# A change to a kernel

A Trainium2 kernel in raw Bass. Each change is traced through the code before it is run; then its result is given, and at the end why.

## The inputs

From the reference program:

~~~python
kernel_name = 'mk_seq_preln_d2_jaxref_r8_b5bab5'
~~~

The reference program's inputs, by name, type and shape:

~~~text
L0_attn_seq: float32 [2, 1024, 128]
L0_attn_ln_g: float32 [128]
L0_attn_ln_b: float32 [128]
L0_attn_in_proj_w: float32 [512, 128]
L0_attn_conv_w: float32 [256, 4]
L0_attn_conv_b: float32 [256]
L0_attn_x_proj_w: float32 [40, 256]
L0_attn_dt_proj_w: float32 [256, 8]
L0_attn_dt_proj_b: float32 [256]
L0_attn_A_log: float32 [256, 16]
L0_attn_D: float32 [256]
L0_attn_out_proj_w: float32 [128, 256]
L0_attn_res_scale: float32 []
L0_ffn_gate_W: float32 [128, 8]
L0_ffn_gate_b: float32 [8]
L0_ffn_W1: float32 [8, 128, 256]
L0_ffn_b1: float32 [8, 256]
L0_ffn_W2: float32 [8, 256, 128]
L0_ffn_b2: float32 [8, 128]
L0_ffn_ln_gamma: float32 [128]
L0_ffn_ln_beta: float32 [128]
L1_attn_Wq: float32 [6, 128, 128]
L1_attn_Wk: float32 [6, 128, 128]
L1_attn_bq: float32 [6, 128]
L1_attn_bk: float32 [6, 128]
L1_attn_ln1_w: float32 [6, 128]
L1_attn_ln1_b: float32 [6, 128]
L1_attn_ln2_w: float32 [6, 128]
L1_attn_ln2_b: float32 [6, 128]
L1_attn_ln3_w: float32 [6, 128]
L1_attn_ln3_b: float32 [6, 128]
L1_attn_W1: float32 [6, 512, 128]
L1_attn_b1: float32 [6, 512]
L1_attn_W2: float32 [6, 128, 512]
L1_attn_b2: float32 [6, 128]
L1_ffn_w_gate: float32 [352, 128]
L1_ffn_w_up: float32 [352, 128]
L1_ffn_w_down: float32 [128, 352]
~~~

## The kernel

This version passes the check below. Parts that the changes do not touch are left out, as marked.

~~~python
from contextlib import ExitStack
import concourse.bass as bass
from concourse import mybir
F32 = mybir.dt.float32
BF16 = mybir.dt.bfloat16
ALU = mybir.AluOpType
ACT = mybir.ActivationFunctionType
AX = mybir.AxisListType
T, D, NT = 2048, 128, 16
B, L, RT = 2, 1024, 8
NL, NHEAD, DH = 6, 16, 8
EPS = 1e-5
ISD = float(1.0 / (8.0 ** 0.5))
# ... lines 14 to 20 stand in the diff
                15: "z0", 16: "z1", 17: "xpbc xpdt", 20: "btp dtp0", 21: "dtp1", 28: "utp0", 29: "utp1"},
         "ACT": {6: "xt", 17: "silu0 silu1 silu2 silu3", 20: "hi dr", 22: "mid bt", 23: "abs0", 24: "abs1 exp", 27: "ln",
                 30: "ut0 ut1"},
         "DVE": {-4: "bn", -3: "var", 0: "xn", 18: "rest", 20: "low", 22: "one", 25: "sum"},
         "POOL": {-3: "pow", 3: "res", 26: "u0", 27: "u1"}}
DONE = {"PE": {14: "outp"}, "ACT": {}, "DVE": {2: "y2", 4: "yz0", 5: "yz1", 14: "x1"}, "POOL": {}}
GATES0 = {"PE": {106: "etr", 108: "egate", 116: "eot"},
          "ACT": {108: "etr", 113: "eexp", 120: "eot"},
          "DVE": {100: "bn0", 103: "n0", 109: "gl", 112: "top"},
          "POOL": {100: "pow0"}}
def side(engine, p):
    out = []
    for k in range(CHUNKS):
        out += [(k, x) for x in DONE[engine].get(p - 32 * (k + 1), "").split()]
        if k:
            out += [(k, x) for x in READY[engine].get(p - 32 * (k - 1), "").split()]
# ... lines 37 to 45 left out
def spare_banks():
    order = in_order("PE", 0) + [x for p in range(-4, CSTEPS + 32) for x in side("PE", p)]
    uses = [(k, x) for k, x in order if x in SPARE]
    table = {}
    for m, (k, x) in enumerate(uses):
        wait = None
# ... lines 52 to 55 left out
        table[x, k] = (6 + m % 2, wait)
    return table
FIRST, SECOND, UNITS = (0, 8, 32, 40), (16, 24, 48, 56), 64
# ... lines 59 to 76 left out
def norms():
    order = [(0, 0)] + [(int(x[2]), j) for p in range(UNITS + 20) for j, x in beside("DVE", p) if x[:2] == "bn"]
# ... lines 79 to 85 left out
def seventh_bank():
    table, last = {}, None
    for p in range(UNITS + 20):
        for j, x in beside("PE", p):
            if x in EXPERTS:
                table[x, j] = last
                name, per, add = EXPERTS[x]
                last = (name, per * j + add)
    return table
TILES = NL * B * RT
BLOCKS = 2 * TILES
PAIRS = BLOCKS * 4
N = 2 * PAIRS
HALF_N = TILES // 4
BLOCK_DUE = {"PE": {},
             "ACT": {(3, "b"): "evac"},
             "DVE": {(5, "m"): "turn"},
             "POOL": {(3, "f"): "rel0 rel1"}}
TILE_DUE = {"PE": {(5, "h"): "attend0 attend1", (6, "g"): "attend2 attend3"},
            "ACT": {},
            "DVE": {(7, "m"): "add1 bn0"},
            "POOL": {}}
HALF_DUE = {"PE": {(17, "h"): "h2t", (18, "h"): "ff1_00 ff1_01", (19, "g"): "ff1_10 ff1_11",
# ... lines 109 to 111 left out
            "ACT": {(18, "b"): "h2c", (19, "b"): "re0", (20, "a"): "re1", (21, "b"): "re2", (24, "a"): "re3",
                (40, "a"): "pjc", (41, "b"): "pjo0", (42, "a"): "pjo1"},
            "DVE": {(11, "e"): "bn10 bn11", (12, "m"): "bn12 bn13", (29, "e"): "add2", (30, "e"): "bn20 bn21 bn22",
                (31, "m"): "bn23"},
            "POOL": {(7, "f"): "pv0", (8, "f"): "pw0", (9, "f"): "ln00 ln01 ln02 ln03 ln04 ln05 ln06",
# ... lines 117 to 126 stand in the diff
        for p in HALF_DUE[engine].get((step - 32 * half - 31, place), "").split():
# ... lines 128 to 135 stand in the diff
        for p in TILE_DUE[engine].get((step - 8 * tile - 7, place), "").split():
            out.append((tile, p))
    for block in range(max(0, step // 4 - 2), min(BLOCKS, step // 4 + 1)):
        for p in BLOCK_DUE[engine].get((step - 4 * block - 3, place), "").split():
            out.append((block, p))
    return out
EMPTIED = {"attend0": ("add1", 1, 1), "h2t": ("h2c", 1, 1), "ff1_00": ("relu", 4, 1), "ff1_10": ("relu", 4, 2),
           "ff1_20": ("relu", 4, 3), "ff1_30": ("relu", 4, 4), "ff2_0": ("add2", 1, 1), "pjt": ("pjc", 1, 5),
           "pjq00": ("pjo", 2, 9), "pjq10": ("pjo", 2, 10)}
def emptied_before():
    table, last = {}, None
    pieces = [(j - 4, x) for u in range(UNITS + 20) for j, x in beside("PE", u)]
    for n, p in pieces + [x for q in range(STEPS) for place in "gh" for x in due("PE", q, place)]:
        if p in EMPTIED:
            table[p, n] = last
            name, per, add = EMPTIED[p]
            last = (name, per * n + add)
# ... lines 153 to 159 left out
class Chain:
    def __init__(self, e, sem):
        self.e, self.sem, self.n = e, sem, 0
    def then(self, inst):
        inst.then_inc(self.sem, 1)
        self.n += 1
        self.e.wait_ge(self.sem, self.n)
def build(nc, io):
    ctx = ExitStack()
    with ctx:
        s = Sems(nc, ctx)
        V, A_, G, PE_ = nc.vector, nc.scalar, nc.gpsimd, nc.tensor
        def sbuf(c, name, shape, dt=F32):
            return c.enter_context(nc.sbuf_tensor(name, shape, dt))
        bank = [ctx.enter_context(nc.psum_tensor(f"bank{i}", [128, 1024], F32)) for i in range(4)]
        def pb(i):
            return bank[i // 2][:, (i % 2) * 512:(i % 2) * 512 + 512]
        X = sbuf(ctx, "X", [128, NT, D])
        ident = sbuf(ctx, "ident", [128, 128])
        tiny = sbuf(ctx, "tiny", [128, 16])
        mhalf = sbuf(ctx, "mhalf", [128, 16])
# ... lines 181 to 213 left out
        BANKS = spare_banks()
        def ln_mem(c, tag, n):
            return [sbuf(c, tag + "_st", [128, n, 6]), sbuf(c, tag + "_mv", [128, n, 2]),
                    *[sbuf(c, tag + x, [128, n]) for x in ("_va", "_rs", "_nb")]]
        LN = {}
        pa.close()
        pk, pn, pm = ExitStack(), ExitStack(), ExitStack()
        QS = sbuf(pk, "QS", [128, 2, NHEAD, 512], BF16)
        KS = sbuf(pk, "KS", [128, 2, NHEAD, L], BF16)
        H = sbuf(pn, "H", [128, 3, RT, 129])
# ... lines 224 to 239 left out
        R = sbuf(pm, "R", [128, NT, D])
        RTr = sbuf(pm, "RTr", [128, T])
        OT = sbuf(pm, "OT", [16, 512])
        EN = [ln_mem(pm, f"en{i}", NT) for i in range(3)]
# ... lines 244 to 257 left out
        ZA = sbuf(pt, "ZA", [128, 2, 4, 128])
        HB = sbuf(pt, "HB", [128, 4, 128])
# ... lines 260 to 267 left out
        spare = QS[:, 0, :, :].rearrange("p h t -> p (h t)").bitcast(F32)
        wg, wd = spare[:, 0:768].rearrange("p (n d) -> p n d", n=6), spare[:, 768:1120]
        wT, wdT = spare[:, 1120:1888].rearrange("p (n d) -> p n d", n=2), spare[:, 1888:2272].rearrange("p (n d) -> p n d", n=3)
        wa_, wc_, ws_, wr_ = spare[:, 2272:3040], spare[:, 3040:3808], spare[:, 3808:3856], spare[:, 3856:3904]
        wo = {"wqk": 0, "w1": 256, "w2": 768, "ln": 1280, "bqk": 1280 + 896, "b1": 1280 + 898}
        pt.close()
        pn.close()
        def rel_of(r0):
# ... lines 276 to 295 stand in the diff
        def next_h(half):
            l, b, hf, u = unit(half)
            return H[:, (u + 2) % 3, 4 * hf:4 * hf + 4, 0:128]
        def w_(name, a=0, n=None):
# ... lines 300 to 307 stand in the diff
            return pb(BANKS[p, j][0]) if scan else pb(6)
        def toks(k):
            return slice(k * CH, k * CH + CH)
        def side_pe(e, k, p):
            o = None
            if (p, k) in BANKS:
                at, wait = BANKS[p, k]
                o = pb(at)
# ... lines 316 to 318 left out
            if p == "trx":
                e.wait_ge(s["xn"], 5 * k + 4)
                for t in range(4):
                    inst = PE_.transpose(o[:, t * 128:t * 128 + 128], XNA[:, t, :], ident[:, :])
                inst.then_inc(s["trx"], 1)
            elif p[:4] == "conv":
                c, j = divmod(int(p[4]), 4)
                o = pb(BANKS[f"conv{4 * c}", k][0])
                if c + j == 0:
                    e.wait_ge(s["xt"], k + 1)
                    e.wait_ge(s["wx"], 4)
                    e.wait_ge(s["mhalf"], 2)
# ... lines 331 to 333 left out
            elif p[0] == "z":
                c = int(p[1])
                PE_.matmul(o, w_("in_proj", 256 + c * 128, 128), XT[:, b, 3 + h * CH:3 + h * CH + CH], start=True, stop=True).then_inc(s["zproj"], 1)
# ... lines 337 to 367 left out
        def scan_pe(e):
# ... lines 369 to 382 left out
            def spread(g):
                k, st_ = divmod(g, 16)
# ... lines 385 to 407 left out
        def fence_pe(e, k):
            e.wait_ge(s["fence_act"], k)
            e.wait_ge(s["fence_dve"], k)
            e.wait_ge(s["fence_pool"], k)
            PE_.matmul(bank[3][0:1, 1023:1024], ident[:, 0:1], ident[:, 0:1], start=True, stop=True).then_inc(s["fence_pe"], 1)
            e.wait_ge(s["fence_pe"], k)
# ... lines 414 to 519 left out
        def attention_pe(e):
            e.wait_ge(s["mask"], 4)
            def scores(x):
                group, hq = divmod(x, 4)
                half, r0 = group // 16, group % 16 * 32
# ... lines 525 to 530 left out
                if x >= 3:
                    e.wait_ge(s["exp"], x - 2)
# ... lines 533 to 537 left out
            def weigh(x):
# ... lines 539 to 541 left out
                if x % 8 == 0 and block:
                    e.wait_ge(s["evac"], block)
                for k in range(4):
                    inst = PE_.matmul(pb(6)[32 * k:32 * k + 32, 256 * grp:256 * grp + 256], dg[:, x // 2 % 3, x % 2, :],
# ... lines 546 to 549 left out
            for q in range(STEPS):
                old = 0 <= q - 2 < PAIRS
                if 2 * q + 3 < N:
                    scores(2 * q + 3)
                for n, p in due("PE", q, "g"):
                    post_pe(e, n, p)
                if old:
# ... lines 557 to 632 stand in the diff
            if p == "xt":
                e.wait_ge(s["trx"], k + 1)
                A_.activation(XT[:, b, 3 + h * CH:3 + h * CH + CH], pb(BANKS["trx", k][0]), ACT.Identity, bias=c_("ln_b"),
                              scale=c_("ln_g")).then_inc(s["xt"], 1)
            elif p[:4] == "silu":
                c = int(p[4]) % 2
                if int(p[4]) < 2:
                    e.wait_ge(s["conv"], 2 * k + c + 1)
                    A_.activation(XS[:, c, toks(k)], pb(BANKS[f"conv{4 * c}", k][0]), ACT.Silu, bias=c_("conv_b", c, 1)).then_inc(s["silu"], 1)
                else:
                    e.wait_ge(s["zproj"], 2 * k + c + 1)
                    A_.activation(Z[:, c, toks(k)], pb(BANKS[f"z{c}", k][0]), ACT.Silu).then_inc(s["silu"], 1)
            elif p == "hi":
                e.wait_ge(s["xproj"], 2 * k + 1)
                A_.activation(BC3[0:96, toks(k)], pb(BANKS["xpbc", k][0])[0:96, :], ACT.Copy).then_inc(s["bc_hi"], 1)
            elif p == "dr":
# ... lines 649 to 651 left out
                A_.activation(DR[:, :], pb(BANKS["xpdt", k][0])[0:8, :], ACT.Copy).then_inc(s["dr"], 1)
            elif p == "mid":
# ... lines 654 to 656 left out
                A_.activation(MB[:, :], rest[:, :], ACT.Copy).then_inc(s["bc_mid"], 1)
            elif p == "bt":
                e.wait_ge(s["btp"], k + 1)
                A_.activation(BT[:, par, :, :], pb(BANKS["btp", k][0])[:, 0:64].rearrange("p (t n) -> p t n", t=4), ACT.Copy).then_inc(s["bt"], 1)
            elif p[:3] == "abs":
# ... lines 662 to 667 left out
                A_.activation(E1[:, c, :], o, ACT.Abs, bias=c_("dt_b", c, 1)).then_inc(s["dt_abs"], 1)
            elif p == "exp":
                e.wait_ge(s["dt_abs"], 2 * k + 2)
                A_.activation(E1[:, :, :], E1[:, :, :], ACT.Exp, scale=-1.0).then_inc(s["dt_exp"], 1)
            elif p == "ln":
                e.wait_ge(s["dt_one"], k + 1)
                A_.activation(E2[:, :, :], E2[:, :, :], ACT.Ln).then_inc(s["dt_ln"], 1)
# ... lines 675 to 679 left out
        def scan_act(e):
# ... lines 681 to 686 left out
            for p in range(-4, CSTEPS + 32):
                if 0 <= p < CSTEPS:
                    g, c = divmod(p, 2)
                    k, st_ = divmod(g, 16)
# ... lines 691 to 707 left out
        def fence_act(e, k):
            A_.activation(tiny[0:1, 1:2], tiny[0:1, 0:1], ACT.Copy).then_inc(s["fence_act"], 1)
            e.wait_ge(s["fence_act"], k)
            e.wait_ge(s["fence_pe"], k)
# ... lines 712 to 746 left out
        def post_act(e, n, p):
# ... lines 748 to 754 left out
            elif p == "h2c":
                e.wait_ge(s["h2t"], n + 1)
                A_.activation(hT[:, :], o, ACT.Copy).then_inc(s["h2c"], 1)
            elif p[:2] == "re":
                fc = int(p[2])
                e.wait_ge(s["ff1"], 8 * n + 2 * fc + 2)
                if fc == 0:
                    e.wait_ge(s["pq_store"], 16 * min(4 + n, HALF_N))
                    if n:
                        e.wait_ge(s["ff2"], 8 * n)
                A_.activation(fT[:, fc, :], o, ACT.Relu, bias=wl(l, "b1", fc, 1)).then_inc(s["relu"], 1)
            elif p == "pjc":
                e.wait_ge(s["pjt"], n + 5)
                A_.activation(hT[:, :], o, ACT.Copy).then_inc(s["pjc"], 1)
            elif p in ("pjo0", "pjo1"):
                i = int(p[3])
                bq = bqs[:, (l + 1) % 2:(l + 1) % 2 + 1]
                if n % 4 == 0 and i == 0:
                    e.wait_ge(s[f"ld_wl{(l + 1) % 2}"], 16 * ((l + 1) // 2 + 1))
                    A_.activation(bq, wl(l + 1, "bqk", 0, 1), ACT.Copy, scale=ISD).then_inc(s["bq"], 1)
                    e.wait_ge(s["bq"], l + 2)
                e.wait_ge(s["pjq"], 4 * n + 2 * i + 18)
                if i == 0 and n > -4:
                    e.wait_ge(s["split"], 16 * n + 64)
                if i == 0:
                    A_.activation(QF[:, 0, :], o, ACT.Identity, bias=bq, scale=ISD).then_inc(s["pjo"], 1)
                else:
                    A_.activation(QF[:, 1, :], o, ACT.Identity, bias=wl(l + 1, "bqk", 1, 1)).then_inc(s["pjo"], 1)
        def attention_act(e):
            def soft(x):
# ... lines 785 to 790 left out
                A_.activation(E[:, x % NE, :], bank[x % 3][:, :], ACT.Exp, bias=NM[:, x % 4:x % 4 + 1],
                              accum_out=ZS[:, pair % 4, j:j + 1]).then_inc(s["exp"], 1)
            for q in range(STEPS):
                for j, place in enumerate("ab"):
                    if q < PAIRS:
# ... lines 796 to 864 stand in the diff
                e.wait_ge(s[f"ld_x{k}"], 16)
                for i in range(4 * k, 4 * k + 4):
                    V.bn_stats(xst[:, i, :], X[:, i, :]).then_inc(s["xbn"], 1)
            elif p == "var":
                e.wait_ge(s["xbn"], 10 * k + 4)
                for i in range(4 * k, 4 * k + 4):
                    V.bn_aggr(xmv[:, i, :], xst[:, i, :]).then_inc(s["xbn"], 1)
                e.wait_ge(s["xbn"], 10 * k + 8)
                V.tensor_scalar(xva[:, k, 0, :], xmv[:, r, 1], EPS, None, ALU.add).then_inc(s["xbn"], 1)
                V.tensor_scalar(xva[:, k, 1, :], xmv[:, r, 1], 1.0 + EPS, EPS * EPS, ALU.mult, ALU.add).then_inc(s["xbn"], 1)
            elif p == "xn":
# ... lines 876 to 878 left out
                for t in range(4):
                    V.tensor_scalar(XNA[:, t, :], X[:, 4 * k + t, :], xmv[:, 4 * k + t, 0:1], xrs[:, k, 1, t:t + 1],
                                    ALU.subtract, ALU.mult).then_inc(s["xn"], 1)
                V.scalar_tensor_tensor(xnb[:, r], xmv[:, r, 0], -1.0, xrs[:, k, 0, :], ALU.mult, ALU.mult).then_inc(s["xn"], 1)
            elif p == "rest":
                e.wait_ge(s["bc_hi"], k + 1)
                V.tensor_tensor(rest[:, :], pb(BANKS["xpbc", k][0])[0:96, :], BC3[0:96, toks(k)], ALU.subtract).then_inc(s["bc_rest"], 1)
            elif p == "low":
                e.wait_ge(s["bc_mid"], k + 1)
                V.tensor_copy(BC3[32:64, toks(k)], MB[32:64, :])
                V.tensor_tensor(BC3[64:96, toks(k)], rest[64:96, :], MB[64:96, :], ALU.subtract).then_inc(s["bc_low"], 1)
            elif p == "one":
                e.wait_ge(s["dt_exp"], k + 1)
                own.then(V.tensor_scalar(E2[:, :, :], E1[:, :, :], 1.0, None, ALU.add))
                V.scalar_tensor_tensor(E1[:, :, :], E2[:, :, :], 1.0, E1[:, :, :], ALU.subtract, ALU.subtract).then_inc(s["dt_one"], 1)
# ... lines 894 to 898 left out
            elif p == "y2":
                for c in range(2):
                    e.wait_ge(s["y"], 32 * k + 30 + c + 1)
                    V.scalar_tensor_tensor(XS[:, c, toks(k)], XS[:, c, toks(k)], c_("D", c, 1), pb(c), ALU.mult, ALU.add).then_inc(s["y2"], 1)
# ... lines 903 to 949 left out
        def fence_dve(e, k):
            V.memset(tiny[0:1, 4:5], 0.0).then_inc(s["fence_dve"], 1)
            e.wait_ge(s["fence_dve"], k)
            e.wait_ge(s["fence_pe"], k)
        def expert_dve(e, own, j, p, scan=False):
            r = tiles(j)
            if p[:2] == "bn":
                k = int(p[2])
                m = NORM[k, j]
                st_, mv, va, rs, nb = EN[k]
                src = X if k != 1 else R
# ... lines 961 to 973 left out
            elif p in ("n0", "n1", "n2"):
                k = int(p[1])
                st_, mv, va, rs, nb = EN[k]
# ... lines 977 to 979 left out
                for i in range(4 * j, 4 * j + 4):
                    dst = H[:, j // 2, i % 8, 0:128] if k == 2 else R[:, i, :]
                    src = R if k == 1 else X
# ... lines 983 to 1050 left out
        def post_dve(e, n, p):
# ... lines 1052 to 1065 left out
            elif p == "bn0":
                a, r = n // 4 % 2, n % 4
                e.wait_ge(s["add1"], n + 1)
                V.bn_stats(st[:, a, 0, r, :], ZA[:, a, r, :]).then_inc(s["tbn0"], 1)
            elif p == "add2":
                e.wait_ge(s["ff2"], 8 * n + 8)
                e.wait_ge(s["h2b"], 4 * n + 4)
                V.tensor_tensor(HB[:, :, :], pb(7).rearrange("p (n d) -> p n d", n=4), ZA[:, n % 2, :, :], ALU.add).then_inc(s["add2"], 1)
            else:
                k, a, t = int(p[2]), n % 2, int(p[3])
                src = (ZA[:, a], ZA[:, a], HB)[k]
                if k == 1:
                    e.wait_ge(s["tln"], 12 * n + 1 + t)
# ... lines 1079 to 1085 stand in the diff
            own.then(V.tensor_scalar(sc, sc, 1.0 / 6.0, 1e-12, ALU.mult, ALU.max))
            own.then(V.reciprocal(rs, sc))
            own.then(V.tensor_scalar(rs, rs, 1.0 - 2.0 ** -22, None, ALU.mult))
# ... lines 1089 to 1096 stand in the diff
                    return
                e.wait_ge(s["scores"], x + 1)
                if x >= 4:
                    e.wait_ge(s["exp"], x - 3)
                V.tensor_reduce(NM[:, x % 4:x % 4 + 1], bank[x % 3][:, :], AX.X, ALU.max, negate=True).then_inc(s["rowmax"], 1)
            rowmax(0)
            for q in range(STEPS):
                rowmax(2 * q + 1)
                if 0 <= q - 1 < PAIRS:
                    pair = q - 1
                    e.wait_ge(s["exp"], 2 * pair + 2)
                    if pair >= 4:
                        e.wait_ge(s["diag"], pair - 3)
                    V.reciprocal(RZ[:, pair % 4, :], ZS[:, pair % 4, :]).then_inc(s["rz"], 1)
# ... lines 1111 to 1150 stand in the diff
            fence_dve(e, 1)
# ... lines 1152 to 1165 stand in the diff
                G.tensor_tensor(xrs[:, k, :, :].rearrange("p a n -> p (a n)"), xva[:, k, :, :].rearrange("p a n -> p (a n)"), mhalf[:, 0:8],
                                ALU.pow).then_inc(s["xrs"], 1)
                e.wait_ge(s["xrs"], 2 * k + 1)
                G.tensor_scalar(xr1[:, 4 * k:4 * k + 4], xrs[:, k, 0, :], 1.0, 1.0, ALU.mult, ALU.add).then_inc(s["xrs"], 1)
            elif p == "res":
                e.wait_ge(s["xn"], 5 * k + 5)
                e.wait_ge(s["xrs"], 2 * k + 2)
                for i in range(4 * k, 4 * k + 4):
                    G.tensor_scalar(X[:, i, :], X[:, i, :], xr1[:, i:i + 1], xnb[:, i:i + 1], ALU.mult, ALU.add).then_inc(s["seq_res"], 1)
# ... lines 1175 to 1181 left out
        def scan_pool(e):
            G.memset(mhalf[:, :], -0.5).then_inc(s["mhalf"], 1)
            e.wait_ge(s["mhalf"], 1)
            e.wait_ge(s["tiny"], 1)
            G.memset(XT[:, :, 0:3], 0.0).then_inc(s["mhalf"], 1)
# ... lines 1187 to 1209 left out
        def fence_pool(e, k):
            G.memset(tiny[0:1, 5:6], 0.0).then_inc(s["fence_pool"], 1)
            e.wait_ge(s["fence_pool"], k)
            e.wait_ge(s["fence_pe"], k)
# ... lines 1214 to 1240 left out
        def post_pool(e, n, p):
            l, b, hf, u = unit(n)
            a = n % 2
            if p[:2] == "pv":
# ... lines 1245 to 1249 left out
                x, y, done = st[:, a, k, :, :], smp[:, a, k, :, :], 24 * n + 8 * k
# ... lines 1251 to 1268 left out
            elif p[:3] == "rel":
                grp = int(p[3])
                e.wait_ge(s["evac"], n + 1)
                y = acc[:, n % 2, 256 * grp:256 * grp + 256].rearrange("p (i c) -> p i c", i=8)
                G.tensor_tensor(y, y, rel_of(n % 16 * 64 + 32 * grp), ALU.mult).then_inc(s["rel"], 1)
            elif p[:2] == "ln":
                k, h, j = int(p[2]), int(p[3]) // 4, int(p[3]) % 4
                src, dst = (ZA[:, a], ZA[:, a], HB)[k], (ZA[:, a], HB, next_h(n))[k]
                two = dst[:, 2 * h:2 * h + 2, :]
                if j < 2:
# ... lines 1279 to 1281 left out
                    G.tensor_scalar(dst[:, t, :], src[:, t, :], smp[:, a, k, t, 1:2], smp[:, a, k, t, 3:4], ALU.mult, ALU.add).then_inc(s["tnorm"], 1)
# ... lines 1283 to 1293 left out
            elif p[:2] == "sp":
                i, t = divmod(int(p[2:4]), 4)
                w = slice(128 * t, 128 * t + 128)
# ... lines 1297 to 1300 left out
                if i:
                    e.wait_ge(s["split"], 16 * n + 64 + 4 * i - 3 + t)
                if i == 0:
                    G.tensor_scalar(PQ[:, 0:2, w], QF[:, :, w], 1.0, 0.0, ALU.mult, ALU.add).then_inc(s["split"], 1)
                elif i == 1:
                    G.tensor_tensor(QF[:, :, w], QF[:, :, w], PQ[:, 0:2, w], ALU.subtract).then_inc(s["split"], 1)
                elif i == 2:
                    G.tensor_scalar(PQ[:, 2:4, w], QF[:, :, w], 1.0, 0.0, ALU.mult, ALU.add).then_inc(s["split"], 1)
                else:
                    G.tensor_tensor(PQ[:, 4:6, w], QF[:, :, w], PQ[:, 2:4, w], ALU.subtract).then_inc(s["split"], 1)
            elif p == "fin":
# ... lines 1312 to 1323 stand in the diff
                e.wait_ge(s["rz"], pair + 1)
                if pair >= 3:
                    e.wait_ge(s["weigh"], 2 * pair - 4)
                G.tensor_tensor(dg[:, pair % 3, :, :], mask[:, :].unsqueeze(1).to_broadcast([128, 2, 32]),
                                RZ[:, pair % 4, :].unsqueeze(2).to_broadcast([128, 2, 32]), ALU.mult).then_inc(s["diag"], 1)
            for q in range(STEPS):
                if 0 <= q - 1 < PAIRS:
# ... lines 1331 to 1358 stand in the diff
        def stack_k(e, n):
            l, b, hf, u = unit(n)
            e.wait_ge(s["pq_store"], 16 * (n + 1))
            e.wait_ge(s["zrows"], 2)
            if l:
                e.wait_ge(s["scores"], 128 * (u - 1))
            for i in range(3):
                for j in range(3):
                    r0 = i * 24 + j * 8
                    e.dma_start(KS[r0:r0 + 8, b, :, hf * 512:hf * 512 + 512],
# ... lines 1369 to 1380 left out
        def store_qk(e, n):
            l, b, hf, u = unit(n)
            e.wait_ge(s["split"], 16 * n + 16)
# ... lines 1384 to 1387 left out
        def attention_sp(e):
# ... lines 1389 to 1397 left out
            e.wait_ge(s["scores"], 64 * (HALF_N - 1))
            e.dma_start(wg, io["f_gu"].rearrange("(n p) d -> p n d", p=128)).then_inc(s["ld_f"], 16)
            e.dma_start(wd, io["f_down"]).then_inc(s["ld_f"], 16)
        def sync(e):
            def load_x(k):
                e.dma_start(X[:, 4 * k:4 * k + 4, :], io["x"][k * CH:k * CH + CH, :].rearrange("(n p) d -> p n d", p=128)).then_inc(s[f"ld_x{k}"], 16)
            load_x(0)
            e.dma_start(cst[:, :], io["cst"]).then_inc(s["ld_cst"], 16)
            e.dma_start(ident[:, :], io["ident"]).then_inc(s["ld_id"], 16)
# ... lines 1407 to 1416 left out
            fence_sp(e, 1)
# ... lines 1418 to 1420 left out
                stack_k(e, n)
                if n == 0:
                    stack_q(e, 0)
            fence_sp(e, 2)
# ... lines 1425 to 1431 stand in the diff
                            X[:, GT * j:GT * j + GT, :]).then_inc(s["store"], 16)
            e.wait_ge(s["store"], 16 * NG)
        block = ctx.enter_context(nc.Block())
        block.tensor(tensor)
# ... lines 1436 to 1439 left out
def kernel(**inputs):
# ... lines 1441 to 1445 left out
    def cols(parts):
        at, where, arrs = 0, {}, []
# ... lines 1448 to 1491 left out
    gu = np.zeros((2, 384, 128), f32)
# ... lines 1493 to 1511 left out
~~~

## The check

Each version is built for the chip and then run in the instruction-level simulator with its race detector on. The run must end, and the outputs must be finite and agree with the reference within bounds. A version can fail by a data race, a semaphore race, a deadlock, NaN or inf, wrong values, a read of memory that it has not written, or a refusal by the build. The simulator fills memory that was never written with NaN and refuses most reads of bytes that still belong to an earlier tile.

## Change 1, to the kernel above

~~~diff
--- before.py
+++ after.py
@@ -14,7 +14,6 @@
 WCOLS = 256 + 512 + 512 + 7 * 128 + 6
 NE = 8
 I_, NBL, GT = 352, 22, 2
-LNQ = {"ln5": 0}
 CH, CHUNKS, NH = 512, 4, 6
 CSTEPS = 32 * CHUNKS
 READY = {"PE": {3: "trx", 6: "conv0", 7: "conv1", 8: "conv2", 9: "conv3", 10: "conv4", 11: "conv5", 12: "conv6", 13: "conv7",
@@ -117,10 +116,39 @@
                 (10, "d"): "ln07", (12, "d"): "pv1", (13, "f"): "pw1", (14, "d"): "ln10", (14, "f"): "ln11 ln12",
                 (15, "f"): "ln13", (16, "f"): "ln14 ln15 ln16 ln17", (17, "f"): "hb0", (18, "f"): "hb1",
                 (31, "d"): "pv2", (33, "d"): "pw2", (35, "f"): "ln20", (36, "d"): "ln21", (36, "f"): "ln22",
-                (37, "d"): "ln23", (37, "f"): "ln24", (38, "d"): "ln25", (38, "f"): "ln26", (39, "d"): "ln27",
+                (37, "d"): "ln23", (37, "f"): "ln24", (38, "d"): "ln25", (38, "f"): "ln26", (39, "d"): "ln27", (39, "f"): "fin",
                 (42, "d"): "sp00 sp01", (42, "f"): "sp02 sp03 sp04", (43, "d"): "sp05", (43, "f"): "sp06 sp07",
                 (44, "d"): "sp08 sp09", (44, "f"): "sp10 sp11 sp12 sp13", (46, "d"): "sp14", (47, "d"): "sp15"}}
-STEPS = PAIRS + 50
+STEPS = PAIRS + 70
+LAST = {"PE": {(13, "g"): "wt", (18, "h"): "tq0", (21, "g"): "gu0", (22, "h"): "tq1", (28, "g"): "gu1", (28, "h"): "ht0",
+               (29, "h"): "dn0", (30, "g"): "gu2", (30, "h"): "ht1", (31, "g"): "tq2", (31, "h"): "dn1",
+               (32, "g"): "gu3", (32, "h"): "ht2", (33, "g"): "tq3", (33, "h"): "dn2", (40, "g"): "gu4",
+               (40, "h"): "ht3 dn3", (42, "g"): "gu5", (42, "h"): "ht4 dn4", (44, "g"): "gu6", (44, "h"): "ht5 dn5",
+               (46, "g"): "gu7", (46, "h"): "ht6 dn6", (48, "h"): "ht7 dn7"},
+        "ACT": {(3, "a"): "nx0", (3, "b"): "nx1", (14, "a"): "wt", (19, "a"): "xq0", (22, "a"): "si0 xq1", (24, "b"): "nx2",
+                (28, "a"): "si1", (28, "b"): "hc0", (30, "a"): "si2", (30, "b"): "hc1", (31, "a"): "xq2",
+                (32, "a"): "si3", (32, "b"): "hc2", (33, "a"): "nx3 xq3", (40, "a"): "si4", (40, "b"): "hc3",
+                (42, "a"): "si5", (42, "b"): "hc4", (44, "a"): "si6", (44, "b"): "hc5", (46, "a"): "si7", (46, "b"): "hc6",
+                (48, "b"): "hc7"},
+        "DVE": {(0, "e"): "ls0 ls1", (7, "m"): "wq0 wq1", (12, "m"): "qt0 ls2", (14, "m"): "qt1", (20, "m"): "sw0 qh0",
+                (31, "m"): "sw1 qh1 rd0", (31, "e"): "qt2", (32, "m"): "sw2 ls3 qh2 rd1", (33, "m"): "qt3", (34, "m"): "sw3 qh3 rd2",
+                (40, "m"): "sw4 qh4 rd3", (42, "m"): "sw5 qh5 rd4", (44, "m"): "sw6 qh6 rd5", (46, "m"): "sw7 qh7 rd6",
+                (48, "m"): "rd7"},
+        "POOL": {(3, "d"): "pr0 pr1", (10, "d"): "wr0 wr1", (18, "d"): "rq0 pr2", (19, "d"): "rq1", (22, "d"): "rh0",
+                 (39, "d"): "rh1 rq2 pr3 rh2 rq3 rh3 rh4 rh5 rh6 rh7"}}
+def last(engine, step, place):
+    return LAST[engine].get((step - PAIRS, place), "").split()
+def quant_order():
+    order = [x for at in LAST["DVE"] for x in LAST["DVE"][at].split() if x[:2] in ("qt", "qh")]
+    assert order == [x.replace("rq", "qt").replace("rh", "qh") for at in LAST["POOL"] for x in LAST["POOL"][at].split() if x[:2] in ("rq", "rh")]
+    return {x: i for i, x in enumerate(order)}
+def sixth_bank():
+    table, before = {}, ("evac", BLOCKS)
+    for x in [x for at in LAST["PE"] for x in LAST["PE"][at].split()]:
+        if x[:2] in ("tq", "dn"):
+            table[x] = before
+            before = ("xqt", int(x[2]) + 1) if x[0] == "t" else ("resid", GT * int(x[2]) + 1)
+    return table
 def due(engine, step, place):
     out = []
     for half in range(max(-2, step // 32 - 3), min(HALF_N, step // 32 + 1)):
@@ -128,8 +156,9 @@
             if p[:2] in ("pj", "sp"):
                 if half < HALF_N - 4:
                     out.append((half, p))
-                elif p == "sp00":
-                    out.append((half, "fin"))
+            elif p == "fin":
+                if half >= HALF_N - 4:
+                    out.append((half, p))
             elif half >= 0:
                 out.append((half, p))
     for tile in range(max(0, step // 8 - 2), min(TILES, step // 8 + 1)):
@@ -276,20 +305,20 @@
             return bass.AP(rel[:, :].tensor, 992 - r0, [[1920, 128], [128, 8], [1, 32]])
         def wl(l, name, a, n):
             return WL[l % 2][:, wo[name] + a:wo[name] + a + n]
-        pf = ExitStack()
-        XN = sbuf(pf, "XF", [128, NT, D])
-        XQ = sbuf(pf, "XQ", [128, NT, D])
-        XQT = sbuf(pf, "XQT", [128, T])
-        QA = sbuf(pf, "QA", [128, 2, T])
-        QP = sbuf(pf, "QP", [128, 2, T])
-        QC = sbuf(pf, "QC", [128, 2, 2, 128])
-        HH = sbuf(pf, "HH", [128, 2, GT, I_])
-        HQ = sbuf(pf, "HQ", [128, 2, GT, I_])
-        ee = sbuf(pf, "ee", [128, 2, I_])
-        HT = sbuf(pf, "HT", [128, 2, 3, 128])
-        LN["ln5"] = ln_mem(pf, "ln5", 16)
-        NG = NT // GT
-        pf.close()
+        room, used = KS[:, :, :, :].rearrange("p b h t -> p (b h t)").bitcast(F32), [0]
+        def part(n):
+            used[0] += n
+            return room[:, used[0] - n:used[0]]
+        XN, XQ = (part(NT * D).rearrange("p (n d) -> p n d", n=NT) for _ in range(2))
+        XQT = part(T)
+        QA, QP = (part(2 * GT * I_).rearrange("p (k n) -> p k n", k=2) for _ in range(2))
+        QC = part(2 * 2 * 64).rearrange("p (k a n) -> p k a n", k=2, a=2)
+        HH, HQ = (part(2 * GT * I_).rearrange("p (k t n) -> p k t n", k=2, t=GT) for _ in range(2))
+        ee = part(2 * I_).rearrange("p (k n) -> p k n", k=2)
+        HT = part(2 * 3 * 128).rearrange("p (k c d) -> p k c d", k=2, c=3)
+        lst, lmv = part(NT * 6).rearrange("p (n k) -> p n k", n=NT), part(NT * 2).rearrange("p (n k) -> p n k", n=NT)
+        lva, lnm, lrs, lnb = (part(NT) for _ in range(4))
+        NG, QUANT, SIXTH = NT // GT, quant_order(), sixth_bank()
         pk.close()
         def unit(half):
             return half // 4, half // 2 % 2, half % 2, half // 2
@@ -300,8 +329,6 @@
             o, w = WAO[name]
             n = w if n is None else n
             return wa[:, o + a:o + a + n]
-        def ln_done(tag, i):
-            return s["ln_out" if i % 2 == 0 else "ln_out_act"], 2 * (LNQ[tag] + i // 4) + i % 4 // 2 + 1
         def tiles(j):
             return slice(4 * j, 4 * j + 4)
         def bank7(p, j, scan):
@@ -557,76 +584,71 @@
                     weigh(2 * q - 4)
                 if 2 * q + 4 < N:
                     scores(2 * q + 4)
+                for p in last("PE", q, "g"):
+                    ffn_pe(e, p)
                 for n, p in due("PE", q, "h"):
                     post_pe(e, n, p)
                 if old:
                     weigh(2 * q - 3)
-            e.wait_ge(s["fp4w"], 2)
-            e.wait_ge(s["exp"], N)
-            e.wait_ge(s["relu"], 4 * HALF_N)
-            e.wait_ge(s["add2"], HALF_N)
-            for i in range(6):
-                inst = PE_.transpose(pb(i // 3)[:, (i % 3) * 128:(i % 3) * 128 + 128], wg[:, i, :], ident[:, :])
-            for i in range(3):
-                w = min(128, 352 - i * 128)
-                inst = PE_.transpose(pb(2)[0:w, i * 128:i * 128 + 128], wd[:, i * 128:i * 128 + w], ident[:, :])
-            inst.then_inc(s["wt"], 1)
-        def ffn_pe(e):
-            e.wait_ge(s["wt_out"], 1)
-            for j in range(4):
-                if j >= 2:
-                    e.wait_ge(s["xqt"], j - 1)
-                e.wait_ge(s["requant"], j + 1)
+                for p in last("PE", q, "h"):
+                    ffn_pe(e, p)
+        def ffn_pe(e, p):
+            j = int(p[2]) if p[2:] else 0
+            if p == "wt":
+                e.wait_ge(s["fp4w"], 2)
+                e.wait_ge(s["exp"], N)
+                for i in range(6):
+                    inst = PE_.transpose(pb(i // 3)[:, (i % 3) * 128:(i % 3) * 128 + 128], wg[:, i, :], ident[:, :])
+                for i in range(3):
+                    w = min(128, 352 - i * 128)
+                    inst = PE_.transpose(pb(2)[0:w, i * 128:i * 128 + 128], wd[:, i * 128:i * 128 + w], ident[:, :])
+                inst.then_inc(s["wt"], 1)
+            elif p[:2] == "tq":
+                e.wait_ge(s["requant"], QUANT[f"qt{j}"] + 1)
+                e.wait_ge(s[SIXTH[p][0]], SIXTH[p][1])
                 for t in range(4):
-                    inst = PE_.transpose(pb(6 + j % 2)[:, t * 128:t * 128 + 128], XQ[:, 4 * j + t, :], ident[:, :])
+                    inst = PE_.transpose(pb(6)[:, t * 128:t * 128 + 128], XQ[:, 4 * j + t, :], ident[:, :])
                 inst.then_inc(s["tr_q"], 1)
-            e.wait_ge(s["xqt"], 4)
-            def gate_up(grp):
-                for t in range(GT):
-                    i = GT * grp + t
+            elif p[:2] == "gu":
+                e.wait_ge(s["xqt"], j // 2 + 1)
+                if j == 0:
+                    e.wait_ge(s["wt_out"], 1)
+                for i in range(GT * j, GT * j + GT):
                     if i >= 2:
                         e.wait_ge(s["swiglu"], i - 1)
                     for a in range(2):
                         inst = PE_.matmul(pb(2 * (i % 2) + a)[:, 0:I_], XQT[:, i * 128:i * 128 + 128], wT[:, a, 0:I_], start=True, stop=True)
                     inst.then_inc(s["gateup"], 1)
-            def down(grp):
+            elif p[:2] == "ht":
+                e.wait_ge(s["requant"], QUANT[f"qh{j}"] + 1)
                 for t in range(GT):
-                    i = GT * grp + t
-                    k = i % 2
-                    e.wait_ge(s["requant"], 4 + grp + 1)
+                    i = GT * j + t
                     if i >= 2:
                         e.wait_ge(s["ht_out"], i - 1)
                     for c in range(3):
                         w = min(128, I_ - c * 128)
-                        inst = PE_.transpose(pb(4 + k)[0:w, c * 128:c * 128 + 128], HQ[:, grp % 2, t, c * 128:c * 128 + w], ident[:, :])
+                        inst = PE_.transpose(pb(4 + t)[0:w, c * 128:c * 128 + 128], HQ[:, j % 2, t, c * 128:c * 128 + w], ident[:, :])
                     inst.then_inc(s["ht"], 1)
+            else:
+                for t in range(GT):
+                    i = GT * j + t
                     e.wait_ge(s["ht_out"], i + 1)
-                    if i >= 2:
+                    if t == 0:
+                        e.wait_ge(s[SIXTH[p][0]], SIXTH[p][1])
+                    elif j:
                         e.wait_ge(s["resid"], i - 1)
+                    else:
+                        e.wait_ge(s["add2"], HALF_N)
                     for c in range(3):
                         w = min(128, I_ - c * 128)
-                        inst = PE_.matmul(pb(6 + k)[:, 0:128], HT[0:w, k, c, :], wdT[0:w, c, :], start=(c == 0), stop=(c == 2))
+                        inst = PE_.matmul(pb(6 + t)[:, 0:128], HT[0:w, t, c, :], wdT[0:w, c, :], start=(c == 0), stop=(c == 2))
                     inst.then_inc(s["down"], 1)
-            gate_up(0)
-            for grp in range(NG + 1):
-                if grp + 1 < NG:
-                    gate_up(grp + 1)
-                if grp:
-                    down(grp - 1)
         def tensor(e):
             scan_pe(e)
             fence_pe(e, 1)
             experts_pe(e)
             fence_pe(e, 2)
             attention_pe(e)
-            fence_pe(e, 3)
-            ffn_pe(e)
-        def ln_act(e, tag, src, dst, n):
-            st_, mv, va, rs, nb = LN[tag]
-            for q in range(n // 4):
-                e.wait_ge(s["ln_nb"], LNQ[tag] + q + 1)
-                for i in (4 * q + 1, 4 * q + 3):
-                    A_.activation(dst[:, i, :], src[:, i, :], ACT.Identity, bias=nb[:, i:i + 1], scale=rs[:, i:i + 1]).then_inc(s["ln_out_act"], 1)
         def side_act(e, k, p):
             b, h = divmod(k, 2)
             par = k % 2
@@ -796,69 +818,43 @@
                         soft(2 * q + j)
                     for n, p in due("ACT", q, place):
                         post_act(e, n, p)
-            e.wait_ge(s["wt"], 1)
-            A_.activation(wT[:, 0, :], pb(0)[:, 0:384], ACT.Copy)
-            A_.activation(wT[:, 1, :], pb(1)[:, 0:384], ACT.Copy)
-            A_.activation(wdT[:, 0:2, :], pb(2)[:, 0:256].rearrange("p (n d) -> p n d", n=2), ACT.Copy)
-            A_.activation(wdT[0:96, 2, :], pb(2)[0:96, 256:384], ACT.Copy).then_inc(s["wt_out"], 1)
-        def ffn_act(e):
-            ln_act(e, "ln5", X, XN, NT)
-            for j in range(4):
+                    for p in last("ACT", q, place):
+                        ffn_act(e, p)
+        def ffn_act(e, p):
+            j = int(p[2]) if p[2:] else 0
+            if p == "wt":
+                e.wait_ge(s["wt"], 1)
+                A_.activation(wT[:, 0, :], pb(0)[:, 0:384], ACT.Copy)
+                A_.activation(wT[:, 1, :], pb(1)[:, 0:384], ACT.Copy)
+                A_.activation(wdT[:, 0:2, :], pb(2)[:, 0:256].rearrange("p (n d) -> p n d", n=2), ACT.Copy)
+                A_.activation(wdT[0:96, 2, :], pb(2)[0:96, 256:384], ACT.Copy).then_inc(s["wt_out"], 1)
+            elif p[:2] == "nx":
+                e.wait_ge(s["ln_nb"], j + 1)
+                for i in range(4 * j, 4 * j + 4):
+                    A_.activation(XN[:, i, :], X[:, i, :], ACT.Identity, bias=lnb[:, i:i + 1], scale=lrs[:, i:i + 1]).then_inc(s["ln_out"], 1)
+            elif p[:2] == "xq":
                 e.wait_ge(s["tr_q"], j + 1)
-                A_.activation(XQT[:, j * 512:j * 512 + 512], pb(6 + j % 2), ACT.Copy).then_inc(s["xqt"], 1)
-            def gate_up(grp):
-                for t in range(GT):
-                    i = GT * grp + t
+                A_.activation(XQT[:, j * 512:j * 512 + 512], pb(6), ACT.Copy).then_inc(s["xqt"], 1)
+            elif p[:2] == "si":
+                for i in range(GT * j, GT * j + GT):
                     e.wait_ge(s["gateup"], i + 1)
                     if i >= 2:
                         e.wait_ge(s["swiglu"], i - 1)
                     A_.activation(ee[:, i % 2, :], pb(2 * (i % 2))[:, 0:I_], ACT.Silu).then_inc(s["fsilu"], 1)
-            def down(grp):
+            else:
                 for t in range(GT):
-                    i = GT * grp + t
-                    k = i % 2
+                    i = GT * j + t
                     e.wait_ge(s["ht"], i + 1)
                     if i >= 2:
                         e.wait_ge(s["down"], i - 1)
-                    A_.activation(HT[:, k, 0:2, :], pb(4 + k)[:, 0:256].rearrange("p (n d) -> p n d", n=2), ACT.Copy)
-                    A_.activation(HT[0:96, k, 2, :], pb(4 + k)[0:96, 256:384], ACT.Copy).then_inc(s["ht_out"], 1)
-            gate_up(0)
-            for grp in range(NG + 1):
-                if grp + 1 < NG:
-                    gate_up(grp + 1)
-                if grp:
-                    down(grp - 1)
+                    A_.activation(HT[:, t, 0:2, :], pb(4 + t)[:, 0:256].rearrange("p (n d) -> p n d", n=2), ACT.Copy)
+                    A_.activation(HT[0:96, t, 2, :], pb(4 + t)[0:96, 256:384], ACT.Copy).then_inc(s["ht_out"], 1)
         def scalar(e):
             scan_act(e)
             fence_act(e, 1)
             experts_act(e)
             fence_act(e, 2)
             attention_act(e)
-            fence_act(e, 3)
-            ffn_act(e)
-        def ln_dve(e, tag, src, dst, n, ready=None):
-            st_, mv, va, rs, nb = LN[tag]
-            q0 = LNQ[tag]
-            for q in range(n // 4 + 1):
-                if q < n // 4:
-                    w = slice(4 * q, 4 * q + 4)
-                    for i in range(4 * q, 4 * q + 4):
-                        if ready:
-                            e.wait_ge(*ln_done(ready, i))
-                        V.bn_stats(st_[:, i, :], src[:, i, :]).then_inc(s["ln_bn"], 1)
-                    e.wait_ge(s["ln_bn"], 9 * (q0 + q) + 4)
-                    for i in range(4 * q, 4 * q + 4):
-                        V.bn_aggr(mv[:, i, :], st_[:, i, :]).then_inc(s["ln_bn"], 1)
-                    e.wait_ge(s["ln_bn"], 9 * (q0 + q) + 8)
-                    V.tensor_scalar(va[:, w], mv[:, w, 1], EPS, None, ALU.add).then_inc(s["ln_bn"], 1)
-                if q:
-                    w = slice(4 * q - 4, 4 * q)
-                    e.wait_ge(s["ln_rstd"], q0 + q)
-                    V.scalar_tensor_tensor(nb[:, w], mv[:, w, 0], -1.0, rs[:, w], ALU.mult, ALU.mult).then_inc(s["ln_nb"], 1)
-                    for i in (4 * q - 4, 4 * q - 2):
-                        V.tensor_scalar(dst[:, i, :], src[:, i, :], mv[:, i, 0:1], rs[:, i:i + 1], ALU.subtract, ALU.mult).then_inc(s["ln_out"], 1)
-            e.wait_ge(*ln_done(tag, n - 1))
-            e.wait_ge(*ln_done(tag, n - 2))
         def side_dve(e, own, k, p):
             r = slice(4 * k, 4 * k + 4)
             if p == "bn":
@@ -1079,7 +1075,7 @@
                 elif t == 0:
                     e.wait_ge(s["add2"], n + 1)
                 V.bn_stats(st[:, a, k, t, :], src[:, t, :]).then_inc(s["tbn"], 1)
-        def fp4_dve(e, own, src, dst, n, x, c, sc, rs, done):
+        def fp4_dve(e, own, src, n, x, c, sc, rs, done):
             def v3(y):
                 return y.rearrange("p (n k) -> p n k", k=16)
             own.then(V.tensor_reduce(sc, v3(src), AX.X, ALU.max, apply_absolute_value=True))
@@ -1089,8 +1085,7 @@
             own.then(V.tensor_tensor(v3(x), v3(src), rs.unsqueeze(2).to_broadcast([128, n // 16, 16]), ALU.mult))
             own.then(V.tensor_scalar(c.bitcast(mybir.dt.uint32), x.bitcast(mybir.dt.uint32), 0x7F800000, None, ALU.bitwise_and))
             own.then(V.tensor_scalar(c, c, 1.0, 1.5 * 2.0 ** 22, ALU.max, ALU.mult))
-            own.then(V.tensor_tensor(x, x, c, ALU.add))
-            V.tensor_tensor(x, x, c, ALU.subtract).then_inc(done, 1)
+            V.tensor_tensor(x, x, c, ALU.add).then_inc(done, 1)
         def attention_dve(e, own):
             def rowmax(x):
                 if x >= N:
@@ -1111,40 +1106,54 @@
                 for n, p in due("DVE", q, "m"):
                     post_dve(e, n, p)
                 rowmax(2 * q + 2)
+                for p in last("DVE", q, "m"):
+                    ffn_dve(e, own, p)
                 for n, p in due("DVE", q, "e"):
                     post_dve(e, n, p)
-            e.wait_ge(s["ld_f"], 32)
-            fp4_dve(e, own, spare[:, 0:768], spare[:, 0:768], 768, wa_, wc_, ws_, wr_, s["fp4_cut"])
-            e.wait_ge(s["fp4w"], 1)
-            fp4_dve(e, own, wd, wd, 352, wa_[:, 0:352], wc_[:, 0:352], ws_[:, 0:22], wr_[:, 0:22], s["fp4_cut"])
-        def ffn_dve(e, own):
-            ln_dve(e, "ln5", X, XN, NT)
-            def quant(u, src, dst, n):
+                for p in last("DVE", q, "e"):
+                    ffn_dve(e, own, p)
+        def ffn_dve(e, own, p):
+            j = int(p[2])
+            r, w = range(4 * j, 4 * j + 4), slice(4 * j, 4 * j + 4)
+            if p == "wq0":
+                e.wait_ge(s["ld_f"], 32)
+                fp4_dve(e, own, spare[:, 0:768], 768, wa_, wc_, ws_, wr_, s["fp4_cut"])
+            elif p == "wq1":
+                e.wait_ge(s["fp4w"], 1)
+                fp4_dve(e, own, wd, 352, wa_[:, 0:352], wc_[:, 0:352], ws_[:, 0:22], wr_[:, 0:22], s["fp4_cut"])
+            elif p[:2] == "ls":
+                e.wait_ge(s["fin"], j + 1)
+                for i in r:
+                    V.bn_stats(lst[:, i, :], X[:, i, :]).then_inc(s["ln_bn"], 1)
+                e.wait_ge(s["ln_bn"], 10 * j + 4)
+                for i in r:
+                    V.bn_aggr(lmv[:, i, :], lst[:, i, :]).then_inc(s["ln_bn"], 1)
+                e.wait_ge(s["ln_bn"], 10 * j + 8)
+                V.tensor_scalar(lva[:, w], lmv[:, w, 1], EPS, None, ALU.add).then_inc(s["ln_bn"], 1)
+                V.tensor_scalar(lnm[:, w], lmv[:, w, 0], -1.0, None, ALU.mult).then_inc(s["ln_bn"], 1)
+            elif p[:2] in ("qt", "qh"):
+                u = QUANT[p]
                 k = u % 2
+                if p[1] == "t":
+                    src = XN[:, w, :].rearrange("p n d -> p (n d)")
+                    e.wait_ge(s["ln_out"], 4 * j + 4)
+                else:
+                    src = HH[:, j % 2, :, :].rearrange("p n d -> p (n d)")
+                    e.wait_ge(s["swiglu"], GT * j + GT)
                 if u >= 2:
                     e.wait_ge(s["requant"], u - 1)
-                fp4_dve(e, own, src, dst, n, QA[:, k, 0:n], QP[:, k, 0:n], QC[:, k, 0, 0:n // 16], QC[:, k, 1, 0:n // 16], s["cut"])
-            for j in range(4):
-                quant(j, XN[:, 4 * j:4 * j + 4, :].rearrange("p n d -> p (n d)"), XQ[:, 4 * j:4 * j + 4, :].rearrange("p n d -> p (n d)"), 512)
-            def gate_up(grp):
+                n = 4 * D if p[1] == "t" else GT * I_
+                fp4_dve(e, own, src, n, QA[:, k, 0:n], QP[:, k, 0:n], QC[:, k, 0, 0:n // 16], QC[:, k, 1, 0:n // 16], s["cut"])
+            elif p[:2] == "sw":
                 for t in range(GT):
-                    i = GT * grp + t
+                    i = GT * j + t
                     e.wait_ge(s["fsilu"], i + 1)
-                    V.tensor_tensor(HH[:, grp % 2, t, :], pb(2 * (i % 2) + 1)[:, 0:I_], ee[:, i % 2, :], ALU.mult).then_inc(s["swiglu"], 1)
-            def down(grp):
+                    V.tensor_tensor(HH[:, j % 2, t, :], pb(2 * (i % 2) + 1)[:, 0:I_], ee[:, i % 2, :], ALU.mult).then_inc(s["swiglu"], 1)
+            else:
                 for t in range(GT):
-                    i = GT * grp + t
+                    i = GT * j + t
                     e.wait_ge(s["down"], i + 1)
-                    V.tensor_tensor(X[:, i, :], pb(6 + i % 2)[:, 0:128], X[:, i, :], ALU.add).then_inc(s["resid"], 1)
-            gate_up(0)
-            for grp in range(NG + 1):
-                if grp + 1 < NG:
-                    gate_up(grp + 1)
-                if grp < NG:
-                    e.wait_ge(s["swiglu"], 2 * grp + 2)
-                    quant(4 + grp, HH[:, grp % 2, :, :].rearrange("p n d -> p (n d)"), HQ[:, grp % 2, :, :].rearrange("p n d -> p (n d)"), GT * I_)
-                if grp:
-                    down(grp - 1)
+                    V.tensor_tensor(X[:, i, :], pb(6 + t)[:, 0:128], X[:, i, :], ALU.add).then_inc(s["resid"], 1)
         def vector(e):
             own = Chain(e, s["dve"])
             scan_dve(e, own)
@@ -1152,14 +1161,6 @@
             experts_dve(e, own)
             fence_dve(e, 2)
             attention_dve(e, own)
-            fence_dve(e, 3)
-            ffn_dve(e, own)
-        def ln_pool(e, tag):
-            st_, mv, va, rs, nb = LN[tag]
-            for q in range(rs.shape[1] // 4):
-                w = slice(4 * q, 4 * q + 4)
-                e.wait_ge(s["ln_bn"], 9 * (LNQ[tag] + q) + 9)
-                G.tensor_tensor(rs[:, w], va[:, w], mhalf[:, 0:4], ALU.pow).then_inc(s["ln_rstd"], 1)
         def side_pool(e, k, p):
             if p == "pow":
                 e.wait_ge(s["xbn"], 10 * k + 10)
@@ -1312,12 +1313,13 @@
                 r0 = b * 8 + 4 * hf
                 e.wait_ge(s["tln"], 12 * n + 12)
                 G.tensor_tensor(X[:, r0:r0 + 4, :], X[:, r0:r0 + 4, :], next_h(n), ALU.add).then_inc(s["fin"], 1)
-        def requant_pool(e, cut, value, dst, x, sc, done):
+        def requant_pool(e, cut, value, dst, x, c, sc, own, done):
             n = sc.shape[1]
             e.wait_ge(cut, value)
+            own.then(G.tensor_tensor(x, x, c, ALU.subtract))
             G.tensor_tensor(dst.rearrange("p (n k) -> p n k", k=16), x.rearrange("p (n k) -> p n k", k=16),
                             sc.unsqueeze(2).to_broadcast([128, n, 16]), ALU.mult).then_inc(done, 1)
-        def attention_pool(e):
+        def attention_pool(e, own):
             e.wait_ge(s["mask"], 4)
             e.wait_ge(s["ld_rel"], 16)
             def diag(pair):
@@ -1331,28 +1333,38 @@
                     diag(q - 1)
                 for n, p in due("POOL", q, "d"):
                     post_pool(e, n, p)
+                for p in last("POOL", q, "d"):
+                    ffn_pool(e, own, p)
                 for n, p in due("POOL", q, "f"):
                     post_pool(e, n, p)
-            requant_pool(e, s["fp4_cut"], 1, spare[:, 0:768], wa_, ws_, s["fp4w"])
-            requant_pool(e, s["fp4_cut"], 2, wd, wa_[:, 0:352], ws_[:, 0:22], s["fp4w"])
-        def ffn_pool(e):
-            ln_pool(e, "ln5")
-            for j in range(4):
-                requant_pool(e, s["cut"], j + 1, XQ[:, 4 * j:4 * j + 4, :].rearrange("p n d -> p (n d)"),
-                             QA[:, j % 2, 0:512], QC[:, j % 2, 0, 0:32], s["requant"])
-            for grp in range(NG):
-                if grp >= 2:
-                    e.wait_ge(s["ht"], 2 * (grp - 2) + 2)
-                requant_pool(e, s["cut"], 5 + grp, HQ[:, grp % 2, :, :].rearrange("p n d -> p (n d)"),
-                             QA[:, grp % 2, 0:GT * I_], QC[:, grp % 2, 0, 0:GT * NBL], s["requant"])
+        def ffn_pool(e, own, p):
+            j = int(p[2])
+            w = slice(4 * j, 4 * j + 4)
+            if p == "wr0":
+                requant_pool(e, s["fp4_cut"], 1, spare[:, 0:768], wa_, wc_, ws_, own, s["fp4w"])
+            elif p == "wr1":
+                requant_pool(e, s["fp4_cut"], 2, wd, wa_[:, 0:352], wc_[:, 0:352], ws_[:, 0:22], own, s["fp4w"])
+            elif p[:2] == "pr":
+                e.wait_ge(s["ln_bn"], 10 * j + 10)
+                own.then(G.tensor_tensor(lrs[:, w], lva[:, w], mhalf[:, 0:4], ALU.pow))
+                G.tensor_tensor(lnb[:, w], lnm[:, w], lrs[:, w], ALU.mult).then_inc(s["ln_nb"], 1)
+            elif p[:2] == "rq":
+                u = QUANT[f"qt{j}"]
+                requant_pool(e, s["cut"], u + 1, XQ[:, w, :].rearrange("p n d -> p (n d)"),
+                             QA[:, u % 2, 0:4 * D], QP[:, u % 2, 0:4 * D], QC[:, u % 2, 0, 0:32], own, s["requant"])
+            else:
+                u = QUANT[f"qh{j}"]
+                if j >= 2:
+                    e.wait_ge(s["ht"], GT * (j - 2) + GT)
+                requant_pool(e, s["cut"], u + 1, HQ[:, j % 2, :, :].rearrange("p n d -> p (n d)"),
+                             QA[:, u % 2, :], QP[:, u % 2, :], QC[:, u % 2, 0, 0:GT * NBL], own, s["requant"])
         def gpsimd(e):
+            own = Chain(e, s["pool"])
             scan_pool(e)
             fence_pool(e, 1)
             experts_pool(e)
             fence_pool(e, 2)
-            attention_pool(e)
-            fence_pool(e, 3)
-            ffn_pool(e)
+            attention_pool(e, own)
         def fence_sp(e, k):
             for n in ("act", "dve", "pool", "pe"):
                 e.wait_ge(s["fence_" + n], k)
@@ -1425,7 +1437,6 @@
             e.dma_start(rel[:, :], io["rel"]).then_inc(s["ld_rel"], 16)
             e.dma_start(WL[1][:, :], io["wl"][1, :, :]).then_inc(s["ld_wl1"], 16)
             attention_sp(e)
-            fence_sp(e, 3)
             for j in range(NG):
                 e.wait_ge(s["resid"], GT * j + GT)
                 e.dma_start(io["out"][j * GT * 128:(j + 1) * GT * 128, :].rearrange("(n p) d -> p n d", p=128),
~~~

### Trace

1. Hunks, in order.
 - `LNQ` goes. `fin` becomes its own piece at (39,"f"), `STEPS` grows to PAIRS+70, and `LAST`, `last`, `quant_order` and `sixth_bank` arrive.
 - `due` filters `fin` by half.
 - Buffers of `pf` become slices of `room`, a float32 view of `KS`.
 - PE, ACT, DVE and POOL FFN bodies become pieces run inside the attention loops. Fence 3 goes on all engines and SP.
 - `fp4_dve` stops at the add; `requant_pool` does the subtract, with a new `Chain` on `s["pool"]`. `ls`/`pr`/`nx` replace the layer norm helpers, with ten `ln_bn` increments per group.

2. Constants: TILES = 96, BLOCKS = 192, PAIRS = 768, N = 1536, HALF_N = 24. Half h places offset o at step 32h+31+o, so half 23 lands at PAIRS+o-1. `fin` of halves 20 to 23 falls at PAIRS-58, -26, +6 and +38. In `due`, step 806 gives half range 22 to 23, so the last `fin` is emitted, after `ln27` at (39,"d"). Its `tln` wait of 12n+12 follows the pieces issued before it. Closed.

3. Does `room` fit? KS holds 2·16·1024 bf16, or 16384 floats. XN+XQ 4096, XQT 6144, QA+QP 8960, QC 9216, HH+HQ 12032, ee 12736, HT 13504, lst+lmv 13632, four vectors 13696. QC needs 44 of 64 columns for n = 704. It fits.

4. Is KS still read when `room` is first written? The first write is `ls0` at DVE step PAIRS, place "e". DVE ran `rowmax(1535)` at q = 767, which waited `scores` >= 1536, so every score matmul has completed. ACT `nx0` writes XN only after `ln_nb`, which POOL raises after `ln_bn` from that DVE code. `wq0` writes QS[:,0], also after it. The stack DMAs into KS precede the scores. The removed fence is covered here.

5. PSUM banks 0 to 5. `wt` waits `exp` N, after which no score bank is live; its output goes to 0, 1 and 2. `gu0` waits `wt_out` 1. For token tile i, banks 2(i%2) and +1 wait `swiglu` i-1, the count for i-2, and swiglu itself waits `fsilu`. `ht` writes banks 4 and 5 and waits `ht_out` i-1. The dropped `relu` and `add2` waits guarded nothing in banks 0 to 2.

6. Bank 6. `sixth_bank` order is tq0, tq1, dn0, tq2, dn1, tq3, dn2, dn3... with waits evac 192, xqt 1, xqt 2, resid 1, xqt 3, resid 3, xqt 4, resid 5. The last evac is at PAIRS+2. Each wait names exactly the preceding reader (resid 2j+1 is the t=0 tile of dn j). Bank 7: dn0 waits `add2` 24 and later ones wait resid i-1 = 2j. `add2` is at PAIRS+28 and dn0 at PAIRS+29. The ff2 places are in left-out lines, but the DVE add2 place follows them by design.

7. Deadlock, early tail. DVE 20 `sw0` waits `fsilu` 2, raised at ACT 22a after PE 21g; DVE has no half-23 piece between step 14 and 28 that PE or ACT needs. ACT 22a `xq1` waits PE 22h, which waits `requant` 2 from POOL 19. The ACT pieces before it include re2 at PAIRS+20; re3 is at PAIRS+23, after `xq1`. PE pieces by 22h would hang only if ff2 sat that early, yet ff2 shares the emptied bank with ff1_3 and must follow re3.

8. Deadlock, middle. PE 30h `ht1` waits requant 4, which is `rh1` in POOL 39d. POOL up to 38f depends on DVE bn2 pieces at PAIRS+29 and +30, and those need only POOL and add2. DVE 31 `sw1 qh1 rd0` uses gu1 (28g), si1 (28a) and dn0 (29h), all earlier. DVE 32 `ls3` waits fin 4, POOL 38f, reachable. Then POOL 39d runs rh1 (cut 4, DVE 31), rq2 (cut 5, `qt2`, ln_out 12 from nx2), pr3 (`ls3`), rh2 (cut 6, `qh2`, which waits requant 4). ACT 33 `nx3` waits ln_nb 4 from pr3; `qt3` waits ln_out 16; rq3, tq3 and xq3 follow. No cycle.

9. Late tail. PE 40h `ht3 dn3`: requant 8 from rh3, whose cut is qh3 at DVE 34; hc3 at ACT 40b follows si4, whose gu4 was issued at 40g. Last trip: gu7, si7, sw7, qh7, rh7 (waits ht 12), ht7, hc7, dn7, rd7, all in forward order. The assertion holds: both sides read t0, t1, h0, h1, t2, h2, t3, h3, h4 to h7.

10. Slot reuse. Quantisation u waits requant u-1, so QA, QP and QC of u-2 are free, including POOL's new read of QP. `rh` j waits ht of j-2 before HQ is reused. HH of j-2 was consumed under `own.then` waits. HT waits `down` i-1; ee waits swiglu i-1. `wq1` waits fp4w 1 before wa_ and wc_ are reused.

11. Is the POOL subtract ordered? `cut` is raised on the last DVE add, after chained c and x writes; `own.then` waits before the multiply reads x, which the Trainium skill's GPSIMD page asks for between cores. lrs to lnb is chained likewise. Operands are SBUF, so legal for GPSIMD. Arithmetic stays (x+c)-c, then scale.

12. X. `rd0` rewrites tiles 0 and 1 after qt0 waited ln_out 4, so nx0 has read them; rd7 follows nx3 the same way. The output DMA waits `resid` per group. `ln_bn` thresholds 10j+4, +8, +10 match 4+4+2. `s["pool"]` relies on the left-out `Sems`.

13. Forecast. Everything traced is ordered. The riskiest access is DVE's write of `lst` over KS, closed by the wait `e.wait_ge(s["scores"], x + 1)` with x = 1535. What remains is the hidden ff2 placement and semaphore naming; a pass is expected.

Verdict before the run: it passes the check (chance of passing: 84 in 100).

### Result

The version passed the check.

## Why change 1 passed

A near version failed with a data race:

~~~text
PsumBankConflict: PSUM bank conflict (core 0): PE WRITE(bank2) and the earlier DVE READ(bank2) both use PSUM bank 4, partitions 0-31, and nothing orders them: the earlier instruction is DVE instruction #3976 and engine PE is only synchronized with DVE instructions through #3975.
Prior Instruction I-44507 : DVE TensorTensor wait:S[s_down]>=1 out=[dt.float32@X_set:[[2048, 128], [1, 128]]] in=[dt.float32@bank2_set+384:[[1024, 128], [1, 128]], dt.float32@X_set:[[2048, 128], [1, 128]]] op=AluOpType.add  update:S[s_resid]++1
[cut]
~~~

From that version to this one (the hunks that bear on the fault; one other is left out):

~~~diff
--- before.py
+++ after.py
@@ -143,4 +143,11 @@
     assert order == [x.replace("rq", "qt").replace("rh", "qh") for at in LAST["POOL"] for x in LAST["POOL"][at].split() if x[:2] in ("rq", "rh")]
     return {x: i for i, x in enumerate(order)}
+def sixth_bank():
+    table, before = {}, ("evac", BLOCKS)
+    for x in [x for at in LAST["PE"] for x in LAST["PE"][at].split()]:
+        if x[:2] in ("tq", "dn"):
+            table[x] = before
+            before = ("xqt", int(x[2]) + 1) if x[0] == "t" else ("resid", GT * int(x[2]) + 1)
+    return table
 def due(engine, step, place):
     out = []
@@ -599,8 +606,5 @@
             elif p[:2] == "tq":
                 e.wait_ge(s["requant"], QUANT[f"qt{j}"] + 1)
-                if j:
-                    e.wait_ge(s["xqt"], j)
-                else:
-                    e.wait_ge(s["evac"], BLOCKS)
+                e.wait_ge(s[SIXTH[p][0]], SIXTH[p][1])
                 for t in range(4):
                     inst = PE_.transpose(pb(6)[:, t * 128:t * 128 + 128], XQ[:, 4 * j + t, :], ident[:, :])
@@ -630,9 +634,13 @@
                     i = GT * j + t
                     e.wait_ge(s["ht_out"], i + 1)
-                    if i >= 2:
+                    if t == 0:
+                        e.wait_ge(s[SIXTH[p][0]], SIXTH[p][1])
+                    elif j:
                         e.wait_ge(s["resid"], i - 1)
+                    else:
+                        e.wait_ge(s["add2"], HALF_N)
                     for c in range(3):
                         w = min(128, I_ - c * 128)
-                        inst = PE_.matmul(pb(4 + t)[:, 384:512], HT[0:w, t, c, :], wdT[0:w, c, :], start=(c == 0), stop=(c == 2))
+                        inst = PE_.matmul(pb(6 + t)[:, 0:128], HT[0:w, t, c, :], wdT[0:w, c, :], start=(c == 0), stop=(c == 2))
                     inst.then_inc(s["down"], 1)
         def tensor(e):
@@ -1146,5 +1154,5 @@
                     i = GT * j + t
                     e.wait_ge(s["down"], i + 1)
-                    V.tensor_tensor(X[:, i, :], pb(4 + t)[:, 384:512], X[:, i, :], ALU.add).then_inc(s["resid"], 1)
+                    V.tensor_tensor(X[:, i, :], pb(6 + t)[:, 0:128], X[:, i, :], ALU.add).then_inc(s["resid"], 1)
         def vector(e):
             own = Chain(e, s["dve"])
~~~

The easiest place to break was the down product's PSUM bank. Among the tail pieces of the passing version `ht` alone uses banks 4 and 5, which the scores have left by then; their only reader there is the ACT copy, covered by `e.wait_ge(s["ht_out"], i - 1)`. The line that keeps this right is `pb(6 + t)[:, 0:128]` in `dn`, matched in the DVE residual add.

The near version wrote and read `pb(4 + t)[:, 384:512]`. The message names a DVE read of `bank2_set+384` waiting `s_down` >= 1, so the residual add of tile 0, in bank 4. The PE write is not identified; it is likely a transpose of `ht1`. Its wait `requant` 4 orders PE after `qh1`, likely through #3975, while `rd0`, next in `sw1 qh1 rd0`, is #3976. Nothing waited on `resid` there. Columns are disjoint, but the bank is one: the message and the Trainium skill's PSUM page both judge by bank and partitions.

Moving to bank 6 creates sharing with `tq`, so `sixth_bank` chains each writer to the preceding reader: `tq2` waits `resid` 1, `dn1` waits `xqt` 3. Bank 7 starts on `add2` 24 and continues on `resid`. A chip run of either version is not run; the page makes the near version's overlap a collision error.

The trace in hindsight. The forecast was right. Steps 5 and 6 decided it: they give banks 4 and 5 to `ht`, and bank 6 a wait on each preceding reader, which closes the near version's fault.

Recounts agree: `room` 13696 of 16384 floats, last `evac` at PAIRS+2, `fin` at PAIRS+38, `tq3` on `resid` 3, `rh7` on `ht` 12.

Step 13 names `lst` over KS as riskiest; the near run points to bank 4 instead. Steps 4 to 7 partly rest on left-out lines: the stack DMAs' order before the scores, the banks of the post pieces, the `ff2` places; step 12 leans on the hidden `Sems`. The pass settles these for the simulator only.

To carry over. When PSUM outputs move between banks in an interleaved PE schedule, list every writer and reader of each whole bank in issue order, and check that each PE write is behind a wait that covers the last reader, directly or through an instruction that itself waited for it, even where the columns are disjoint.
